# A change to a kernel

A Trainium2 kernel in Tile for eight cores. Each change is traced through the code before it is run; then its result is given, and at the end why.

## The inputs

From the reference program:

~~~python
kernel_name = 'mk_adaln_d1_jaxref_r4_f7cf9a'
~~~

The reference program's inputs, by name, type and shape, before any split over the cores:

~~~text
L0_attn_x: bfloat16 [4, 1024, 512]
L0_attn_ln1_g: bfloat16 [512]
L0_attn_ln1_b: bfloat16 [512]
L0_attn_ln2_g: bfloat16 [512]
L0_attn_ln2_b: bfloat16 [512]
L0_attn_tm_w: bfloat16 [512]
L0_attn_tm_u: bfloat16 [512]
L0_attn_tm_mu_r: bfloat16 [512]
L0_attn_tm_mu_k: bfloat16 [512]
L0_attn_tm_mu_v: bfloat16 [512]
L0_attn_tm_Wr: bfloat16 [512, 512]
L0_attn_tm_Wk: bfloat16 [512, 512]
L0_attn_tm_Wv: bfloat16 [512, 512]
L0_attn_tm_Wout: bfloat16 [512, 512]
L0_attn_cm_mu_r: bfloat16 [512]
L0_attn_cm_mu_k: bfloat16 [512]
L0_attn_cm_Wr: bfloat16 [512, 512]
L0_attn_cm_Wk: bfloat16 [512, 512]
L0_attn_cm_Wv: bfloat16 [512, 512]
L0_ffn_Wr: bfloat16 [8, 512]
L0_ffn_Wg: bfloat16 [8, 352, 512]
L0_ffn_Wu: bfloat16 [8, 352, 512]
L0_ffn_Wd: bfloat16 [8, 512, 352]
L0_ffn_Wsg: bfloat16 [704, 512]
L0_ffn_Wsu: bfloat16 [704, 512]
L0_ffn_Wsd: bfloat16 [512, 704]
L0_c: bfloat16 [4, 512]
L0_wmod: bfloat16 [512, 3072]
~~~

## The kernel

This version passes the check below. Parts that the changes do not touch are left out, as marked.

~~~python
import concourse.bass as bass
import concourse.tile as tile
from concourse import mybir
from concourse.libnrt import PhysicalAddress
from concourse.replica_groups import get_dma_mask_from_physical, logical_to_physical_core_id
BF = mybir.dt.bfloat16
F16 = mybir.dt.float16
F32 = mybir.dt.float32
I32 = mybir.dt.int32
U16 = mybir.dt.uint16
ALU = mybir.AluOpType
ACTF = mybir.ActivationFunctionType
AXX = mybir.AxisListType.X
ET = mybir.EngineType
AX = ("core_a", "core_b", "hbm")
AB = ("core_a", "core_b")
EPS = 1e-5
GROUPS = [list(range(8))]
R = 126
FT = [(0, 128), (128, 128), (256, 96)]
TW = ("tm_Wr", "tm_Wk", "tm_Wv", "tm_Wout", "cm_Wr", "cm_Wk", "cm_Wv")
def input_shard_spec():
    s = {"L0_attn_x": (AB, None, None)}
    for w in TW:
        s["L0_attn_" + w] = (AB, "hbm")
    for w in ("Wg", "Wu", "Wd"):
        s["L0_ffn_" + w] = (AX, None, None)
    s["L0_ffn_Wsg"] = ("hbm", AB)
    s["L0_ffn_Wsu"] = ("hbm", AB)
    s["L0_ffn_Wsd"] = (AB, "hbm")
    return s
def kernel(tc, ins, outs):
    nc = tc.nc
    out = outs[0]
    A = lambda n: ins["L0_attn_" + n]
    Fw = lambda n: ins["L0_ffn_" + n]
    V, S, G, PE, SP = nc.vector, nc.scalar, nc.gpsimd, nc.tensor, nc.sync
    import contextlib
    es = contextlib.ExitStack()
    with es:
        pool = lambda n, b=1: es.enter_context(tc.sbuf_pool(name=n, bufs=b))
        cp, wp, ap_, kp = pool("const"), pool("wts"), pool("act"), pool("work", 2)
        ps = es.enter_context(tc.psum_pool(name="ps", bufs=3))
        pt_cm = tc.psum_pool(name="pt", bufs=1)
        pt = pt_cm.__enter__()
        ep_cm = tc.sbuf_pool(name="early", bufs=1)
        ep = ep_cm.__enter__()
        mm = lambda: ps.tile([128, 512], F32, tag="mm", name="mm")
        ma = lambda: pt.tile([128, 512], F32, tag="ma", name="ma", bufs=2)
        tq = lambda: pt.tile([128, 1024], BF, tag="ma", name="tq", bufs=2)
        mb = lambda: pt.tile([128, 512], F32, tag="mb", name="mb", bufs=1)
        tp = lambda: pt.tile([128, 1024], BF, tag="tp", name="tp", bufs=2)
        man = contextlib.ExitStack()
        man.enter_context(tc.manual_schedule(engines={ET.PE, ET.Activation, ET.DVE, ET.Pool}))
        big = lambda i: ap_.tile([128, 4112], BF, tag=f"big{i}", name=f"big{i}")
        nat1 = ep.tile([128, 1792], BF, tag="nat", name="nat1")[:].rearrange("p (i n) -> p i n", i=7)
# ... lines 57 to 60 left out
        S.dma_start(out=wm[:, :, 512:1024], in_=wmod[:, :, 512:1024])
        S.dma_start(out=wm[:, :, 0:512], in_=wmod[:, :, 0:512])
        vrowA = kp.tile([6, 512], BF, tag="r2", name="vrowA")
        vrowB = kp.tile([12, 512], BF, tag="t2", name="vrowB")
        cown = kp.tile([1, 512], BF, tag="z", name="cown")
        xhr = kp.tile([2, 512], BF, tag="z", name="xhr")
        call = kp.tile([4, 512], BF, tag="t2", name="call")
        pid = nc.sync.partition_id()
        SP.dma_start(out=cown[:], in_=ins["L0_c"][bass.ds(pid // 2, 1), :])
        x_sb = ap_.tile([128, 4, 512], BF, name="x_sb")
# ... lines 71 to 81 left out
        ns = ap_.tile([128, 2052], BF, tag="xa", name="ns")
# ... lines 83 to 88 left out
        wms = ep.tile([128, 4, 256], BF, name="wms")
        SP.dma_start(out=wms[:], in_=wmod[:, :, bass.ds(pid * 256 + 1024, 256)])
        natm = ep.tile([88, 2, 4, 512], BF, name="natm")
        for i, w in enumerate(("Wg", "Wu")):
            SP.dma_start(out=natm[:, i], in_=Fw(w)[0, :, :].rearrange("(a p) n -> p a n", p=88))
        zerob = cp.tile([128, 128], BF, name="zerob")
        G.memset(zerob[:], 0.0)
        ident = cp.tile([128, 128], BF, name="ident")
# ... lines 97 to 102 left out
        mhalf = cp.tile([128, 8], F32, name="mhalf")
        G.memset(mhalf[:], -0.5)
        onesm = cp.tile([128, 128], BF, name="onesm")
        G.memset(onesm[:], 1.0 / 512)
        mtab = cp.tile([128, 8, 5], F32, name="mtab")
# ... lines 108 to 111 left out
        masks = cp.tile([128, 5], F32, name="masks")
# ... lines 113 to 117 left out
        s_bc = ep.tile([128, 512], BF, name="s_bc")
        a_bc = ep.tile([128, 512], BF, name="a_bc")
        onesb = cp.tile([128, 128], BF, name="onesb")
        G.memset(onesb[:], 1.0)
        tri = cp.tile([128, 128], BF, name="tri")
# ... lines 123 to 126 left out
        iota8 = cp.tile([128, 8], F32, name="iota8")
        io(iota8[:], [[1, 8]], base=0, channel_multiplier=0)
        it16 = cp.tile([128, 8, 16], F16, name="it16")
        io(it16[:], [[0, 8], [1, 16]], base=0, channel_multiplier=0)
        it64 = cp.tile([128, 64], F16, name="it64")
        io(it64[:], [[16, 64]], base=0, channel_multiplier=0)
        val4 = cp.tile([128, 2], F32, name="val4")
        io(val4[:], [[512, 2]], base=0, channel_multiplier=4)
        ebase = cp.tile([128, 16], F32, name="ebase")
        G.memset(ebase[:], 2.718281828459045)
        pidx = cp.tile([128, 1], I32, name="pidx")
        io(pidx[:], [[0, 1]], base=0, channel_multiplier=1)
        plo = cp.tile([128, 2], I32, name="plo")
        plof = cp.tile([128, 2], F32, name="plof")
        Qm = cp.tile([128, 128], F16, name="Qm")
        R8 = cp.tile([128, 8], F32, name="R8")
        def consts_v():
            V.tensor_scalar(plo[:, 0:1], pidx[:], 15, None, ALU.bitwise_and)
            V.tensor_scalar(plo[:, 1:2], pidx[:], 4, None, ALU.arith_shift_right)
            V.tensor_copy(plof[:], plo[:])
            V.tensor_scalar(Qm[:], it16[:].rearrange("p a b -> p (a b)"), plof[:, 0:1], None, ALU.is_equal)
            V.tensor_scalar(R8[:], iota8[:], plof[:, 1:2], None, ALU.is_equal)
        src1 = ep.tile([128, 3, 256], BF, name="src1")
        src2 = ep.tile([128, 1024], BF, name="src2")
        src3 = ep.tile([128, 1096], BF, name="src3")
        src4 = wp.tile([128, 2848], BF, name="src4")
        src5 = wp.tile([128, 1536], BF, name="src5")
        dst1 = wp.tile([128, 8, 768], BF, name="dst1")
        dst2 = wp.tile([128, 8, 1024], BF, name="dst2")
        dst3 = wp.tile([128, 8, 1096], BF, name="dst3")
        dst4 = wp.tile([128, 8, 2848], BF, name="dst4")
        dst5 = wp.tile([128, 8, 1536], BF, name="dst5")
        def fill(n, t):
            p = t()
            for _ in range(n):
                PE.matmul(p[:], zerob[:], x_sb[:, 0, :], start=True, stop=True)
        def src_1():
            p = tp()
            for i in range(3):
                for j in range(2):
                    PE.transpose(p[:, (i * 2 + j) * 128:(i * 2 + j + 1) * 128], nat1[:, i, j * 128:(j + 1) * 128], ident[:])
            S.copy(src1[:].rearrange("p a b -> p (a b)"), p[:, 0:768])
        def src_2():
            p = tp()
            for i in range(4):
                for j in range(2):
                    PE.transpose(p[:, (i * 2 + j) * 128:(i * 2 + j + 1) * 128], nat1[:, 3 + i, j * 128:(j + 1) * 128], ident[:])
            S.copy(src2[:], p[:])
            return load_natd()
        def load_natd():
            t = ep.tile([128, 1792], BF, tag="nat", name="natd")[:, 0:1408].rearrange("p (a n) -> p a n", a=4)
            SP.dma_start(out=t, in_=Fw("Wd")[0, :, :].rearrange("(a p) n -> p a n", p=128))
            return t
# ... lines 180 to 192 left out
        def src_3c(p, q, pm):
            S.copy(src3[:, 0:704], p[:, 0:704])
            S.copy(src3[:, 704:960], q[:, 0:256])
            S.copy(src3[0:96, 960:1088], q[0:96, 256:384])
            S.copy(src3[:, 1088:1096], pm[:, 0:8])
        def src_4(i, k2_, eng):
            p = tp()
            for kk in range(2):
                k = k2_ * 2 + kk
                for a in range(4):
                    PE.transpose(p[:, kk * 352 + a * 88:kk * 352 + (a + 1) * 88], natm[:, i, a, k * 128:(k + 1) * 128], ident[0:88, 0:88])
            (S.copy if eng == "S" else V.tensor_copy)(src4[:, i * 1408 + k2_ * 704:i * 1408 + (k2_ + 1) * 704], p[:, 0:704])
        def src_5(f, eng):
            f0, fn = FT[f]
            p = tp()
            for dt in range(4):
                PE.transpose(p[0:fn, dt * 128:(dt + 1) * 128], natd[:, dt, f0:f0 + fn], ident[:])
            (S.copy if eng == "S" else V.tensor_copy)(src5[0:fn, f * 512:(f + 1) * 512], p[0:fn, 0:512])
# ... lines 211 to 213 left out
        warm = cp.tile([128, 1], F32, name="warm")
        S.activation(warm[:], mhalf[:, 0:1], ACTF.Sigmoid)
        src_1()
        ccol = cp.tile([128, 4, 5], F32, name="ccol")
        vcA = cp.tile([128, 4, 6], F32, name="vcA")
        xhc = cp.tile([128, 4, 2], F32, name="xhc")
        vcB = cp.tile([128, 4, 4], F32, name="vcB")
        wrT = cp.tile([128, 4, 8], BF, name="wrT")
        def c_own():
            pv = tp()
            for k in range(4):
                PE.transpose(pv[:, 2 * k:2 * k + 1], cown[:, k * 128:(k + 1) * 128], ident[0:1, 0:1])
            V.tensor_copy(ccol[:, :, 4], pv[:, 0:8:2])
            S.activation(sg[:, :, 4], ccol[:, :, 4], ACTF.Sigmoid)
            V.tensor_mul(sc[:, :, 4], sg[:, :, 4], ccol[:, :, 4])
            V.tensor_copy(scb[:], sc[:, :, 4:5].to_broadcast([128, 4, 128]))
        def c_all():
            pv = tp()
            for k in range(4):
                PE.transpose(pv[:, 4 * k:4 * k + 4], call[:, k * 128:(k + 1) * 128], ident[0:4, 0:4])
            V.tensor_copy(ccol[:, :, 0:4], pv[:, 0:16].rearrange("p (k v) -> p k v", k=4))
            S.activation(sg[:, :, 0:4], ccol[:, :, 0:4], ACTF.Sigmoid)
            V.tensor_mul(sc[:, :, 0:4], sg[:, :, 0:4], ccol[:, :, 0:4])
        def vecs_a():
            pv = tp()
            for k in range(4):
                PE.transpose(pv[:, k * 6:k * 6 + 6], vrowA[:, k * 128:(k + 1) * 128], ident[0:6, 0:6])
            V.tensor_copy(vcA[:], pv[:, 0:24].rearrange("p (k v) -> p k v", k=4))
            V.tensor_scalar(ub[:], vcA[:, :, 5], 18.420680743952367, None, ALU.add)
        def halo_cols():
            pv = tp()
            for k in range(4):
                PE.transpose(pv[:, k * 2:k * 2 + 2], xhr[:, k * 128:(k + 1) * 128], ident[0:2, 0:2])
            V.tensor_copy(xhc[:], pv[:, 0:8].rearrange("p (k v) -> p k v", k=4))
        def vecs_b():
            pv = tp()
            for k in range(4):
                PE.transpose(pv[:, k * 12:k * 12 + 12], vrowB[:, k * 128:(k + 1) * 128], ident[0:12, 0:12])
            V.tensor_copy(vcB[:], pv[:, 0:48].rearrange("p (k v) -> p k v", k=4)[:, :, 0:4])
            V.tensor_copy(wrT[:], pv[:, 0:48].rearrange("p (k v) -> p k v", k=4)[:, :, 4:12])
        def vc(name, k):
            if name in vecA:
                i = vecA.index(name)
                return vcA[:, k, i:i + 1]
            i = vecB.index(name)
            return vcB[:, k, i:i + 1]
        ub = cp.tile([128, 4], F32, name="ub")
        def lhs1(w, ct, dt):
            o = w * 256 + (ct % 2) * 128
            return dst1[:, dt * 2 + ct // 2, o:o + 128]
        def lhs2(w, ct, dt):
            o = w * 256 + (ct % 2) * 128
            return dst2[:, dt * 2 + ct // 2, o:o + 128]
        def row2(w, ct):
            o = w * 256 + (ct % 2) * 128
            return dst2[:, ct // 2:8:2, o:o + 128]
        r4 = lambda p: p[:].rearrange("p (a b) -> p a b", a=4)
        cc_cm = tc.collective(replica_groups=GROUPS, shared_outs=[dst1[:], dst2[:], dst3[:], dst4[:], dst5[:]], sems=10)
        cc1 = cc_cm.__enter__()
        def gather(i, d, s_):
            sap = s_[:].rearrange("p a b -> p (a b)") if len(s_.shape) == 3 else s_[:]
            inc = cc1.remote_dma_broadcast_einops(d[:], sap, remote_sem=cc1.sems[i], repeat="R p f -> S p R f",
                                                  local_sem=cc1.sems[5 + i])
            cc1.wait_inc(cc1.sems[5 + i], G.remote_dma_broadcast_local_sem_inc, acquire_for_writing=[s_[:]])
            cc1.wait_inc(cc1.sems[i], inc, acquire=[d[:]])
        gather(0, dst1, src1)
        sg = cp.tile([128, 4, 5], F32, name="sg")
        sc = cp.tile([128, 4, 5], BF, name="sc")
        scb = cp.tile([128, 4, 128], BF, name="scb")
        def mod_row(src):
            p = mm()
            for k in range(4):
                PE.matmul(p[:], scb[:, k, :], src[:, k, :], start=(k == 0), stop=(k == 3))
            return p
        def mod_cols():
            pv = tp()
            for i, t in enumerate((s_bc, a_bc)):
                for k in range(4):
                    PE.transpose(pv[:, (i * 4 + k) * 2:(i * 4 + k) * 2 + 1], t[0:1, k * 128:(k + 1) * 128], ident[0:1, 0:1])
            V.tensor_copy(mcol[:, 0:8], pv[:, 0:16:2])
        def newstat():
            mv = kp.tile([128, 2, 2], F32, tag="mv", bufs=4, name="mv")
            rs = kp.tile([128, 2], F32, tag="rs", bufs=4, name="rs")
            return mv, rs
        def bn(st_, u, src):
            st = kp.tile([128, 6], F32, tag="st", bufs=6, name="st")
            V.bn_stats(st[:], src)
            V.bn_aggr(st_[0][:, u, :], st[:])
        def powr(dst, src, n):
            G.tensor_scalar(dst, src, EPS, None, ALU.add)
            G.tensor_tensor(dst, dst, mhalf[:, 0:n], ALU.pow)
        def rstd(st_):
            powr(st_[1][:], st_[0][:, :, 1], 2)
        def apply(st_, u, dst, src, eng):
            mv, rs = st_
            if eng == "S":
                nm = kp.tile([128, 1], F32, tag="nm", bufs=4, name="nm")
                V.scalar_tensor_tensor(nm[:], mv[:, u, 0:1], -1.0, rs[:, u:u + 1], ALU.mult, ALU.mult)
                S.activation(dst, src, ACTF.Identity, bias=nm[:], scale=rs[:, u:u + 1])
            else:
                V.tensor_scalar(dst, src, mv[:, u, 0:1], rs[:, u:u + 1], ALU.subtract, ALU.mult)
        class Halo:
            def __init__(self, src, n):
                self.src, self.n = src, n
            def sums(self):
                n = self.n
                e = kp.tile([128, 4, 4], F32, tag="he", name="he")[:, :, 0:2 * n]
                hl = kp.tile([128, 2, 4, 4], BF, tag="hl", name="hl")[:, :, :, 0:2 * n]
                V.tensor_copy(e[:, :, 0:n], self.src)
                V.tensor_mul(e[:, :, n:2 * n], self.src, self.src)
                V.tensor_copy(hl[:, 0], e)
                V.tensor_sub(hl[:, 1], e, hl[:, 0])
                self.hl = hl
            def sums_pe(self):
                n = self.n
                self.p = mm()
                for i in range(2):
                    for k in range(4):
                        PE.matmul(self.p[:, 0:2 * n], onesm[:], self.hl[:, i, k, :], start=(i == 0 and k == 0), stop=(i == 1 and k == 3))
            def stat(self):
                n = self.n
                self.m = kp.tile([128, 4], F32, tag="hm_", name="hm_")
                V.tensor_copy(self.m[:, 0:2 * n], self.p[:, 0:2 * n])
                q = kp.tile([128, 2], F32, tag="hq", name="hq")
                V.tensor_mul(q[:, 0:n], self.m[:, 0:n], self.m[:, 0:n])
                V.tensor_sub(q[:, 0:n], self.m[:, n:2 * n], q[:, 0:n])
                powr(q[:, 0:n], q[:, 0:n], n)
                self.q = q
                z = kp.tile([128, 4, 2], F32, tag="hz", name="hz")
                V.tensor_sub(z[:, :, 0:n], self.src, self.m[:, 0:n].unsqueeze(1).to_broadcast([128, 4, n]))
                self.z = z
            def out(self, dst, sc_, of_):
                n, z = self.n, self.z
                V.tensor_mul(z[:, :, 0:n], z[:, :, 0:n], self.q[:, 0:n].unsqueeze(1).to_broadcast([128, 4, n]))
                V.tensor_mul(z[:, :, 0:n], z[:, :, 0:n], sc_.to_broadcast([128, 4, n]))
                V.tensor_add(dst, z[:, :, 0:n], of_.to_broadcast([128, 4, n]))
        def transposed(pz, z, u):
            for k in range(4):
                PE.transpose(pz[:, k * 256 + u * 128:k * 256 + (u + 1) * 128], z[:, k * 128:(k + 1) * 128], ident[:])
        h_sb = ap_.tile([128, 4, 512], BF, tag="h_sb", name="h_sb")
        hT = ap_.tile([128, 4, 514], BF, tag="hT", name="hT")
        xa = ap_.tile([128, 2052], BF, tag="xa", name="xa")[:, 0:2048].rearrange("p (t d) -> p t d", t=4)
        h2T = ap_.tile([128, 2052], BF, tag="h2T", name="h2T")[:].rearrange("p (k n) -> p k n", k=4)
        hraw = cp.tile([128, 4, 2], F32, name="hraw")
        zt2 = lambda: kp.tile([128, 2, 512], BF, tag="z", name="z", bufs=2)
        zt = cp.tile([128, 4, 2], F32, name="zt")
        xah = cp.tile([128, 4, 1], F32, name="xah")
        zh = cp.tile([128, 4, 1], F32, name="zh")
        hz_ = lambda g: h_sb[:, 2 * g:2 * g + 2, :]
        def evac(dst, pz, sc_, of_):
            for k in range(4):
                S.activation(dst(k), pz[:, k * 256:(k + 1) * 256], ACTF.Identity, bias=of_(k), scale=sc_(k))
        def mixes(dsts, srcT, mus, lo, n, soff, ways):
            dl = kp.tile([128, 4, 258], BF, tag="dl", name="dl")
            cur = [srcT[:, k, lo + soff:lo + soff + n] for k in range(4)]
            prv = [srcT[:, k, lo + soff - 1:lo + soff - 1 + n] for k in range(4)]
            def one(i, k):
                d, mu, way = dsts[i], mus[i], ways[i]
                if i == 0:
                    V.tensor_sub(dl[:, k, 0:n], cur[k], prv[k])
                if way == "G":
                    S.activation(d[:, k, lo:lo + n], dl[:, k, 0:n], ACTF.Identity, scale=vc(mu, k))
                    G.tensor_tensor(d[:, k, lo:lo + n], d[:, k, lo:lo + n], prv[k], ALU.add)
                elif way == "S":
                    S.activation(d[:, k, lo:lo + n], dl[:, k, 0:n], ACTF.Identity, scale=vc(mu, k))
                    V.tensor_add(d[:, k, lo:lo + n], d[:, k, lo:lo + n], prv[k])
                else:
                    V.scalar_tensor_tensor(d[:, k, lo:lo + n], dl[:, k, 0:n], vc(mu, k), prv[k], ALU.mult, ALU.add)
            return [[(lambda i=i, k=k: one(i, k)) for k in range(4)] for i in range(len(dsts))]
        def run(l):
            for f in l:
                f()
        def rkv_pe(g, dt):
            lo, n = (0, 257) if g == 0 else (257, 256)
            pr, pk, pv_ = mm(), mm(), ma() if g == 0 and dt in (1, 2) else mb()
            for w, p, src in ((1, pk, xk), (0, pr, xr), (2, pv_, xv)):
                for ct in range(4):
                    PE.matmul(p[:, 0:n], lhs1(w, ct, dt), src[:, ct, lo:lo + n], start=(ct == 0), stop=(ct == 3))
            return pr, pk, pv_
        def rkv_post(g, dt, ps_):
            lo, n = (0, 257) if g == 0 else (257, 256)
            pr, pk, pv_ = ps_
            ks_ = kp.tile([128, 257], BF, tag="sk", name="sk")
            S.activation(ks_[:, 0:n], pk[:, 0:n], ACTF.Sigmoid, bias=ub[:, dt:dt + 1])
            rs_ = kp.tile([128, 257], BF, tag="sr", name="sr")
            S.activation(rs_[:, 0:n], pr[:, 0:n], ACTF.Sigmoid)
            vs_ = kp.tile([128, 257], BF, tag="sv", name="sv")
            V.tensor_mul(vs_[:, 0:n], pv_[:, 0:n], ks_[:, 0:n])
            V.tensor_mul(rw[:, dt, lo:lo + n], vs_[:, 0:n], rs_[:, 0:n])
        def rkv(g, dt):
            rkv_post(g, dt, rkv_pe(g, dt))
        def wout(g):
            pp = []
            for u in range(2):
                tt = g * 2 + u
                p = ma()
                PE.matmul(p[:], ident[:], h_sb[:, tt, :], start=True, stop=False)
                for ct in range(4):
                    PE.matmul(r4(p), rw[:, ct, 1 + tt * 128:129 + tt * 128], row2(0, ct), start=False, stop=(ct == 3))
                pp.append(p)
            return pp
        def wout_halo():
            p = mm()
            for dt in range(4):
                for ct in range(4):
                    PE.matmul(p[:, dt:dt + 1], lhs2(0, ct, dt), rw[:, ct, 0:1], start=(ct == 0), stop=(ct == 3))
            V.tensor_add(xah[:, :, 0], hraw[:, :, 1], p[:, 0:4])
        ga = cp.tile([128, 512], BF, name="ga")
        gb = cp.tile([128, 512], BF, name="gb")
        def late_a():
            mr = cp.tile([128, 8, 2, 4], F32, name="mr")
            V.tensor_mul(mr[:], dst3[:, :, 1088:1096].rearrange("p r (t b) -> p r t b", t=2),
                         masks[:, 1:5].unsqueeze(1).unsqueeze(1).to_broadcast([128, 8, 2, 4]))
            mv_ = cp.tile([128, 16], F32, name="mvl")
# ... lines 428 to 430 left out
            gs = cp.tile([128, 16], F32, name="gs")
# ... lines 432 to 436 left out
            V.tensor_copy(mcol[:, 16:20], mv_[:, 12:16])
            return mv_
        def late_dg(mv_, o):
            dgs = []
            for k in range(4):
                dg = kp.tile([128, 128], BF, tag="dA", name="dg", bufs=4)
                V.tensor_scalar(dg[:], ident[:], mv_[:, o + k:o + k + 1], None, ALU.mult)
                dgs.append(dg)
            return dgs
        def late_row(dst, dgs):
            p = mm()
            for k in range(4):
                PE.matmul(p[:, k * 128:(k + 1) * 128], onesb[:], dgs[k][:], start=True, stop=True)
            S.copy(dst[:], p[:])
        k2 = ap_.tile([128, 4, 514], BF, tag="hT", name="k2")
        def s2_base(g):
            for tt in (2 * g, 2 * g + 1):
                G.tensor_tensor(xa[:, tt, :], xa[:, tt, :], ga[:], ALU.mult)
                G.tensor_tensor(xa[:, tt, :], xa[:, tt, :], x_sb[:, tt, :], ALU.add)
        def s2_k(g, dt):
            lo = g * 256
            p = mm()
            for ct in range(4):
                PE.matmul(p[:, 0:256], lhs2(2, ct, dt), xk[:, ct, lo:lo + 256], start=(ct == 0), stop=(ct == 3))
            rk = kp.tile([128, 256], BF, tag="rk", name="rk")
            S.activation(rk[:], p[:, 0:256], ACTF.Relu)
            V.tensor_mul(k2[:, dt, lo:lo + 256], rk[:], rk[:])
        def s2_r(tt):
            p = mm()
            for ct in range(4):
                PE.matmul(r4(p), xr[:, ct, tt * 128:(tt + 1) * 128], row2(1, ct), start=(ct == 0), stop=(ct == 3))
            r2 = kp.tile([128, 512], BF, tag="r2", name="r2")
            S.activation(r2[:], p[:], ACTF.Sigmoid)
            V.tensor_mul(r2[:], r2[:], ga[:])
            return r2
        def s2_v(tt, r2):
            p = mm()
            for ct in range(4):
                PE.matmul(r4(p), k2[:, ct, tt * 128:(tt + 1) * 128], row2(3, ct), start=(ct == 0), stop=(ct == 3))
            t = kp.tile([128, 512], BF, tag="t2", name="t2")
            V.tensor_mul(t[:], p[:], r2[:])
            V.tensor_add(x1[:, tt, :], t[:], xa[:, tt, :])
        rt = [dict(), dict()]
        t_ = lambda g, shape, dt_, name: ap_.tile(shape, dt_, name=f"{name}{g}")
        def r_logits(g):
            p = mm()
            for u in range(2):
                for k in range(4):
                    PE.matmul(p[:, u * 8:u * 8 + 8], hms[g][:, u * 128:(u + 1) * 128, k], wrT[:, k, :], start=(k == 0), stop=(k == 3))
            m8 = t_(g, [128, 2, 8], F32, "m8")
            ix = t_(g, [128, 2, 8], mybir.dt.uint32, "ix")
            for u in range(2):
                V.max(m8[:, u, :], p[:, u * 8:u * 8 + 8])
            for u in range(2):
                V.max_index(ix[:, u, :], m8[:, u, :], p[:, u * 8:u * 8 + 8])
            ixf = t_(g, [128, 2, 2], F32, "ixf")
            V.tensor_copy(ixf[:], ix[:, :, 0:2].rearrange("p u c -> p c u"))
            M = t_(g, [128, 2, 2, 8], BF, "M")
            V.tensor_tensor(M[:].rearrange("p c u e -> p (c u) e"), iota8[:].unsqueeze(1).to_broadcast([128, 4, 8]),
                            ixf[:].rearrange("p c u -> p (c u)").unsqueeze(2).to_broadcast([128, 4, 8]), ALU.is_equal)
            Ms = t_(g, [128, 2, 8], BF, "Ms")
            V.tensor_add(Ms[:], M[:, 0], M[:, 1])
            rt[g].update(m8=m8, ixf=ixf, M=M, Ms=Ms)
        def r_slots(g):
            ms = rt[g]["Ms"]
            p = mm()
            PE.matmul(p[:, 0:8], tri[:], ms[:, 0, :], start=True, stop=True)
            PE.matmul(p[:, 8:16], onesb[:], ms[:, 0, :], start=True, stop=False)
            PE.matmul(p[:, 8:16], tri[:], ms[:, 1, :], start=False, stop=True)
            PE.matmul(p[:, 16:24], onesb[:], ms[:, 0, :], start=True, stop=False)
            PE.matmul(p[:, 16:24], onesb[:], ms[:, 1, :], start=False, stop=True)
            sm_ = t_(g, [128, 2, 2, 8], F32, "smk")
            V.tensor_tensor(sm_[:], rt[g]["M"][:], p[:, 0:16].rearrange("p (u e) -> p u e", u=2).unsqueeze(1).to_broadcast([128, 2, 2, 8]), ALU.mult)
            cnt = t_(g, [128, 9], F32, "cnt")
            V.tensor_scalar(cnt[:, 0:8], p[:, 16:24], 1.0, float(R), ALU.max, ALU.min)
            pos = t_(g, [128, 4], F32, "pos")
            V.reduce_sum(pos[:], sm_[:].rearrange("p c u e -> p (c u) e"), axis=AXX)
            V.reduce_max(cnt[:, 8:9], p[:, 16:24], axis=AXX)
            ov = t_(g, [128, 4], F32, "ov")
            V.tensor_scalar(ov[:], pos[:], R - 0.5, 4096.0, ALU.is_ge, ALU.mult)
            sl = t_(g, [128, 4], F32, "sl")
            V.scalar_tensor_tensor(sl[:], rt[g]["ixf"][:].rearrange("p c u -> p (c u)"), 128.0, pos[:], ALU.mult, ALU.add)
            rt[g]["cnt"] = cnt
            if g == 1:
                V.tensor_max(cnt[:], cnt[:], rt[0]["cnt"][:])
            V.tensor_add(sl[:], sl[:], ov[:])
            if g == 1:
                cnti = t_(g, [128, 9], I32, "cnti")
                V.tensor_copy(cnti[:], cnt[:])
                rt[0]["cnti"] = cnti
            si = t_(g, [128, 4], I32, "si")
            V.tensor_copy(si[:], sl[:])
            V.tensor_scalar(si[:], si[:], 15, None, ALU.bitwise_and)
            lo = t_(g, [128, 4], F32, "lo")
            V.tensor_copy(lo[:], si[:])
            hi = t_(g, [128, 4], F32, "hi")
            V.tensor_sub(hi[:], sl[:], lo[:])
            rt[g].update(sl=sl, lo=lo, hi=hi)
        def r_lists(g):
            p = mm()
            for j in range(4):
                a = kp.tile([128, 128], F16, tag="dA", name="dA", bufs=4)
                V.tensor_scalar(a[:], it16[:].rearrange("p a b -> p (a b)"), rt[g]["lo"][:, j:j + 1], None, ALU.is_equal)
                b = kp.tile([128, 64], F16, tag="dB", name="dB", bufs=4)
                V.tensor_scalar(b[:], it64[:], rt[g]["hi"][:, j:j + 1], val4[:, j % 2:j % 2 + 1], ALU.is_equal, ALU.mult)
                PE.matmul(p[:, 0:64], a[:], b[:], start=(j == 0), stop=(j == 3))
            idx = cp.tile([128, 64], U16, name=f"idx{g}")
            V.tensor_copy(idx[:], p[:, 0:64])
            rt[g]["idx"] = idx
        def r_picks(g, p):
            sl = rt[g]["sl"]
            ia = t_(g, [128, 4], F32, "ia")
            V.tensor_scalar(ia[:], sl[:], 511.5, None, ALU.is_lt)
            sb_ = t_(g, [128, 4], F32, "sb")
            V.tensor_scalar(sb_[:], sl[:], 1023.0, -638.0, ALU.min, ALU.add)
            q = t_(g, [128, 2, 4], F32, "pq")
            V.scalar_tensor_tensor(q[:, 0], sl[:], -126.0, ia[:], ALU.add, ALU.mult)
            ib = t_(g, [128, 4], F32, "ib")
            V.tensor_scalar(ib[:], sl[:], 511.5, None, ALU.is_gt)
            V.tensor_mul(q[:, 1], sb_[:], ib[:])
            V.tensor_scalar(q[:], q[:], 126.0, 2.0, ALU.add, ALU.mult)
            rb = t_(g, [128, 8, 8], F16, "rb")
            V.tensor_mul(rb[:], q[:].rearrange("p a b -> p (a b)").unsqueeze(2).to_broadcast([128, 8, 8]), R8[:].unsqueeze(1).to_broadcast([128, 8, 8]))
            PE.matmul(p[:, 0:64], Qm[:], rb[:].rearrange("p a b -> p (a b)"), start=True, stop=True)
            pidx_ = t_(g, [128, 64], U16, "pidx")
            V.tensor_copy(pidx_[:], p[:, 0:64])
            rt[g]["pidx"] = pidx_
        def r_exp(g):
            m8 = rt[g]["m8"]
            d = t_(g, [128, 2, 8], F32, "dd")
            V.tensor_sub(d[:], m8[:], m8[:, :, 0:1].to_broadcast([128, 2, 8]))
            e1 = t_(g, [128, 2, 8], F32, "e1")
            G.tensor_tensor(e1[:].rearrange("p u e -> p (u e)"), ebase[:], d[:].rearrange("p u e -> p (u e)"), ALU.pow)
            rt[g]["e1"] = e1
        def r_weights(g):
            e1 = rt[g]["e1"]
            sm2 = t_(g, [128, 2], F32, "sm2")
            V.reduce_sum(sm2[:], e1[:], axis=AXX)
            V.reciprocal(sm2[:], sm2[:])
            w = t_(g, [128, 2, 2], F32, "w")
            V.tensor_mul(w[:], e1[:, :, 0:2], sm2[:].unsqueeze(2).to_broadcast([128, 2, 2]))
            rt[g]["w"] = w
        def overflow(rr, fp):
            flag = nc.values_load(rr[0]["cnti"][0:1, 8:9], engines=[ET.PE, ET.Activation, ET.DVE], min_val=0, max_val=512,
                                  skip_runtime_bounds_check_because="a count of the 512 tokens of a core")
            with tc.If(flag > R):
                for g in range(2):
                    dense(g, rr[g], fp, (bases, x1)[g])
        def dense(g, r, fp, base):
                hm = hms[g]
                wf = fp.tile([128, 2, 8], F32, tag="wf", name="wf")
                wg = fp.tile([128, 2, 8], F32, tag="wg", name="wg")
                V.tensor_mul(wf[:], r["M"][:, 0], r["w"][:, :, 0:1].to_broadcast([128, 2, 8]))
                V.tensor_mul(wg[:], r["M"][:, 1], r["w"][:, :, 1:2].to_broadcast([128, 2, 8]))
                V.tensor_add(wf[:], wf[:], wg[:])
                acc = [kp.tile([128, 512], F32, tag="dl", name="acc") for u in range(2)]
                for u in range(2):
                    V.memset(acc[u][:], 0.0)
                for e in range(8):
                    gu = fp.tile([128, 3, 256], BF, tag="fgu", name="fgu")
                    for f, (f0, fn) in enumerate(FT):
                        pg, pu = mm(), mm()
                        for k in range(4):
                            PE.matmul(pg[0:fn, 0:256], dst4[:, e, k * 352 + f0:k * 352 + f0 + fn], hm[:, :, k], start=(k == 0), stop=(k == 3))
                        for k in range(4):
                            PE.matmul(pu[0:fn, 0:256], dst4[:, e, 1408 + k * 352 + f0:1408 + k * 352 + f0 + fn], hm[:, :, k], start=(k == 0), stop=(k == 3))
                        sl = fp.tile([128, 256], BF, tag="fsl", name="fsl")
                        S.activation(sl[0:fn, :], pg[0:fn, 0:256], ACTF.Silu)
                        V.tensor_mul(gu[0:fn, f, :], sl[0:fn, :], pu[0:fn, 0:256])
                    for u in range(2):
                        p = mm()
                        for f, (f0, fn) in enumerate(FT):
                            PE.matmul(p[:], gu[0:fn, f, u * 128:(u + 1) * 128], dst5[0:fn, e, f * 512:(f + 1) * 512], start=(f == 0), stop=(f == 2))
                        V.scalar_tensor_tensor(acc[u][:], p[:], wf[:, u, e:e + 1], acc[u][:], ALU.mult, ALU.add)
                for u in range(2):
                    V.tensor_mul(acc[u][:], acc[u][:], gb[:])
                    V.tensor_add(base[:, g * 2 + u, :], base[:, g * 2 + u, :], acc[u][:])
                V.memset(r["w"][:], 0.0)
        def shared(g):
            hm = hms[g]
            gu = w1[:, 4096:5632].rearrange("p (h f n) -> p h f n", h=2, f=3)
            def up_pe(hh, f):
                f0, fn = FT[f]
                pp = mm()
                for j in range(2):
                    for k in range(4):
                        PE.matmul(pp[0:fn, j * 256:(j + 1) * 256], dst3[:, k * 2 + hh, j * 352 + f0:j * 352 + f0 + fn], hm[:, :, k], start=(k == 0), stop=(k == 3))
                return pp
            def up_post(hh, f, pp):
                f0, fn = FT[f]
                sl = late.tile([128, 256], BF, tag="sl", name="sl", bufs=2)
                S.activation(sl[0:fn, :], pp[0:fn, 0:256], ACTF.Silu)
                V.tensor_mul(gu[0:fn, hh, f, :], sl[0:fn, :], pp[0:fn, 256:512])
            def down(u):
                tt = g * 2 + u
                p = mm()
                for hh in range(2):
                    for f, (f0, fn) in enumerate(FT):
                        PE.matmul(r4(p), gu[0:fn, hh, f, u * 128:(u + 1) * 128], dst3[0:fn, hh:8:2, 704 + f * 128:704 + (f + 1) * 128],
                                  start=(hh == 0 and f == 0), stop=(hh == 1 and f == 2))
                t = kp.tile([128, 512], BF, tag="t2", name="t2")
                V.tensor_mul(t[:], p[:], gb[:])
                V.tensor_add(bases[:, tt, :], t[:], x1[:, tt, :])
            hf = [(hh, f) for hh in range(2) for f in range(3)]
            return (lambda i: up_pe(*hf[i])), (lambda i, pp: up_post(*hf[i], pp)), down
        def gather_e(e2):
            hg = late.tile([128, 2, 256, 4], BF, tag="hg", name="hg", bufs=2)
            for g in range(2):
                G.indirect_copy(hg[:, g, 0:255, :], hms[g], rt[g]["idx"][:, e2 * 16:(e2 + 1) * 16], i_know_this_is_slow=True)
            return hg
        def up_e(e, hgp, set_):
            n = nc.values_load(rt[0]["cnti"][0:1, e:e + 1], engines=[ET.PE], min_val=1, max_val=R,
                               skip_runtime_bounds_check_because="clamped to 1..R by max and min")
            r0, r1 = PE.shape_register(2 * e), PE.shape_register(2 * e + 1)
            PE.move_shape([r0, r1], [[(4, n), (1024, 2)], [(1, n), (128, 2)]])
            ba, bb, bc = set_
            o2 = lambda b, i: b[:, i * 256:(i + 1) * 256].rearrange("p (g n) -> p g n", g=2)[:, :, 0:R]
            hg = hgp[:, :, (e % 2) * 128:(e % 2) * 128 + R, :]
            for j in range(2):
                for f, (f0, fn) in enumerate(FT):
                    o = o2((ba, bb)[j], f) if f < 2 else o2(bc, j)
                    for k in range(4):
                        PE.matmul(o.shape_from_register(r1),
                                  dst4[:, e, j * 1408 + k * 352 + f0:j * 1408 + k * 352 + f0 + 128],
                                  hg[:, :, :, k].shape_from_register(r0), start=(k == 0), stop=(k == 3))
            sl = late.tile([128, 768], BF, tag="esl", name="esl", bufs=2)
            gu = late.tile([128, 768], BF, tag="egu", name="egu", bufs=2)
            S.activation(sl[:, 0:512], ba[:], ACTF.Silu)
            S.activation(sl[:, 512:768], bc[:, 0:256], ACTF.Silu)
            V.tensor_mul(gu[:, 0:512], sl[:, 0:512], bb[:])
            V.tensor_mul(gu[:, 512:768], sl[:, 512:768], bc[:, 256:512])
            return gu, r1, o2
        def down_e(e, gu, r1, o2):
            for dt in range(4):
                for f, (f0, fn) in enumerate(FT):
                    PE.matmul(o2(py[dt // 2], dt % 2).shape_from_register(r1),
                              dst5[:, e, f * 512 + dt * 128:f * 512 + (dt + 1) * 128],
                              o2(gu, f).shape_from_register(r1), start=(f == 0), stop=(f == 2))
            for i in range(2):
                V.tensor_scalar(y[:, :, 0, e * 128:e * 128 + R, i], o2(py[0], i), mcol[:, 16 + i:17 + i], None, ALU.mult)
                S.activation(y[:, :, 1, e * 128:e * 128 + R, i], o2(py[1], i), ACTF.Identity, scale=mcol[:, 18 + i:19 + i])
        def picks(g, grp):
            for j in range(2):
                G.indirect_copy(ysel[g][:, grp, j], y[:, g, j, grp * 512:(grp + 1) * 512, :],
                                rt[g]["pidx"][:, grp * 32:(grp + 1) * 32], i_know_this_is_slow=True)
        def combine(tt):
            g, u = tt // 2, tt % 2
            pp = []
            for c in range(2):
                p = mm()
                o = (c * 2 + u) * 128
                for k in range(4):
                    for grp in range(2):
                        PE.matmul(p[:, k * 128:(k + 1) * 128], ysel[g][:, grp, k // 2, o:o + 128, k % 2], ident[:], start=(grp == 0), stop=(grp == 1))
                pp.append(p)
            w = rt[g]["w"]
            t = kp.tile([128, 512], F32, tag="dl", name="cmb")
            V.scalar_tensor_tensor(t[:], pp[0][:], w[:, u, 0:1], bases[:, tt, :], ALU.mult, ALU.add)
            V.scalar_tensor_tensor(outT[tt], pp[1][:], w[:, u, 1:2], t[:], ALU.mult, ALU.add)
        mcol = cp.tile([128, 20], F32, name="mcol")
        xrk = big(0)[:].rearrange("p (a k n) -> p a k n", a=2, k=4)
        xr, xk = xrk[:, 0], xrk[:, 1]
        xsrc = lambda g: [x_sb[:, g * 2 + u, :] for u in range(2)]
        hsrc = lambda g: [h_sb[:, g * 2 + u, :] for u in range(2)]
        c_own()
# ... lines 702 to 707 left out
        pa = mod_row(wm[:, :, 512:1024])
        S.activation(a_bc[:], pa[:], ACTF.Identity, bias=1.0)
        for u in range(2):
            bn(st0[1], u, xsrc(1)[u])
        rstd(st0[1])
        apply(st0[0], 1, hsrc(0)[1], xsrc(0)[1], "S")
        apply(st0[0], 0, hsrc(0)[0], xsrc(0)[0], "V")
        halo_cols()
        H0 = Halo(xhc[:], 2)
# ... lines 717 to 721 left out
        for u in range(2):
            apply(st0[1], u, hsrc(1)[u], xsrc(1)[u], "V")
        H0.stat()
        add_s(0)
# ... lines 726 to 737 left out
        add_s(1)
        z10 = zt2()
        for u in range(2):
            apply(st1[0], u, z10[:, u], hsrc(0)[u], "V")
        H1.stat()
        gather(1, dst2, src2)
        vecs_a()
        s3 = src_3()
        pz0 = tp()
        for u in range(2):
            transposed(pz0, z10[:, u], u)
        for u in range(2):
            bn(st1[1], u, hsrc(1)[u])
        rstd(st1[1])
        g1_ = lambda k: vc("ln1_g", k)
        b1_ = lambda k: vc("ln1_b", k)
        evac(lambda k: hT[:, k, 2:258], pz0, g1_, b1_)
        H1.out(zt[:], vcA[:, :, 0:1], vcA[:, :, 1:2])
        V.tensor_scalar(hT[:, :, 0:2], zt[:], maskc, None, ALU.mult)
# ... lines 757 to 762 left out
        run(m0[0][0:2])
        z11 = zt2()
        for u in range(2):
            apply(st1[1], u, z11[:, u], hsrc(1)[u], "V")
        run(m0[0][2:4])
        pz1 = tp()
        for u in range(2):
            transposed(pz1, z11[:, u], u)
        run(m0[2])
        src_4(0, 0, "S")
        evac(lambda k: hT[:, k, 258:514], pz1, g1_, b1_)
        run(m0[1])
        src_4(0, 1, "S")
# ... lines 776 to 808 left out
        q12 = rkv_pe(1, 2)
        z20 = zt2()
        apply(st2[0], 1, z20[:, 1], pp0[1][:], "S")
        apply(st2[0], 0, z20[:, 0], pp0[0][:], "V")
        rkv_post(1, 2, q12)
        H2.out(zh[:], vcB[:, :, 0:1], vcB[:, :, 1:2])
        V.tensor_scalar(h2T[:, :, 0:1], zh[:], maskc, None, ALU.mult)
        q13 = rkv_pe(1, 3)
        dgb = late_dg(mvl, 12)
        pz0 = tp()
        for u in range(2):
            transposed(pz0, z20[:, u], u)
        late_row(gb, dgb)
        g2_ = lambda k: vc("ln2_g", k)
        b2_ = lambda k: vc("ln2_b", k)
        rkv_post(1, 3, q13)
        evac(lambda k: h2T[:, k, 1:257], pz0, g2_, b2_)
        for u in range(2):
            S.copy(xa[:, u, :], pp0[u][:])
        fill(5, mb)
        pp1 = wout(1)
        N2 = ("cm_mu_k", "cm_mu_r")
        n0 = mixes((xk, xr), h2T, N2, 0, 256, 1, "VG")
        run(n0[0])
        run(n0[1])
        for u in range(2):
            bn(st2[1], u, pp1[u][:])
        rstd(st2[1])
        for dt in range(4):
            s2_k(0, dt)
        s2_base(0)
        z21 = zt2()
        apply(st2[1], 1, z21[:, 1], pp1[1][:], "S")
        apply(st2[1], 0, z21[:, 0], pp1[0][:], "V")
        r20 = [s2_r(tt) for tt in (0, 1)]
        pz1 = tp()
        for u in range(2):
            transposed(pz1, z21[:, u], u)
        fill(6, mb)
        evac(lambda k: h2T[:, k, 257:513], pz1, g2_, b2_)
        for u in range(2):
            S.copy(xa[:, 2 + u, :], pp1[u][:])
        ep_cm.__exit__(None, None, None)
        late = es.enter_context(tc.sbuf_pool(name="late", bufs=1))
        w1 = wp.tile([128, 8, 768], BF, tag="dst1", name="w1")[:].rearrange("p a b -> p (a b)")
        x1 = w1[:, 0:2048].rearrange("p (t d) -> p t d", t=4)
        hms = [w1[:, 2048 + 1024 * g:3072 + 1024 * g].rearrange("p (n k) -> p n k", k=4) for g in range(2)]
        land = nc.dram_tensor("land", [8, 4, 128, 512], BF)
        bases = ap_.tile([128, 4, 512], BF, tag="h_sb", name="bases")
        st3 = [newstat() for g in range(2)]
        n1 = mixes((xk, xr), h2T, N2, 256, 256, 1, "VG")
        run(n1[0])
        for tt in (0, 1):
            s2_v(tt, r20[tt])
        run(n1[1])
        for dt in range(4):
            s2_k(1, dt)
        s2_base(1)
        for u in range(2):
            bn(st3[0], u, x1[:, u, :])
        rstd(st3[0])
        r21 = [s2_r(tt) for tt in (2, 3)]
        z30 = zt2()
        apply(st3[0], 1, z30[:, 1], x1[:, 1, :], "S")
        apply(st3[0], 0, z30[:, 0], x1[:, 0, :], "V")
        c3 = lambda k: mcol[:, 12 + k:13 + k]
        b3 = lambda k: mcol[:, 8 + k:9 + k]
        for tt in (2, 3):
            s2_v(tt, r21[tt - 2])
        pz0 = tp()
        for u in range(2):
            transposed(pz0, z30[:, u], u)
        evac(lambda k: hms[0][:, :, k], pz0, c3, b3)
        for u in range(2):
            bn(st3[1], u, x1[:, 2 + u, :])
        rstd(st3[1])
        upe0, upo0, down0 = shared(0)
        r_logits(0)
        z31 = zt2()
        apply(st3[1], 1, z31[:, 1], x1[:, 3, :], "S")
        apply(st3[1], 0, z31[:, 0], x1[:, 2, :], "V")
        r_slots(0)
        pz1 = tp()
        for u in range(2):
            transposed(pz1, z31[:, u], u)
        r_exp(0)
        sq = [upe0(0), upe0(1)]
        evac(lambda k: hms[1][:, :, k], pz1, c3, b3)
        r_lists(0)
        r_logits(1)
        r_exp(1)
        pt_cm.__exit__(None, None, None)
        pb = es.enter_context(tc.psum_pool(name="pb", bufs=1))
        set0 = [pb.tile([128, 512], F32, name=f"set{i}") for i in range(3)]
        py = [pb.tile([128, 512], F32, name=f"py{i}") for i in range(2)]
        for b in set0 + py:
            PE.matmul(b[:], zerob[:], x_sb[:, 0, :], start=True, stop=True)
        r_slots(1)
        for i in range(2):
            upo0(i, sq[i])
        r_lists(1)
        hgs = [gather_e(0)]
        for i in range(2, 6):
            upo0(i, upe0(i))
        for g in range(2):
            r_weights(g)
        overflow(rt, late)
        outA = ap_.tile([128, 2052], BF, tag="xa", name="outA")
        outT = [outA[:, t * 512:(t + 1) * 512] for t in range(4)]
        y = wp.tile([128, 8, 1024], BF, tag="dst2", name="y")[:].rearrange("p e n -> p (e n)").rearrange("p (g j n i) -> p g j n i", g=2, j=2, i=2)
        ysel = [big(g)[:, 0:4096].rearrange("p (a j n i) -> p a j n i", a=2, j=2, i=2) for g in range(2)]
        sets = [set0, [mm() for i in range(3)]]
        for b in sets[1]:
            PE.matmul(b[:], zerob[:], x_sb[:, 0, :], start=True, stop=True)
        for g in range(2):
            for j in range(2):
                G.memset(y[:, g, j].rearrange("p (e n) i -> p e n i", e=8)[:, :, R:128, :], 0.0)
        of = out[:, :, :].rearrange("b t d -> (b t) d").rearrange("(r t p) d -> r t p d", r=8, t=4)
        prev = None
        for e in range(8):
            if e % 2 == 0 and e < 6:
                hgs.append(gather_e(e // 2 + 1))
            if e == 6:
                picks(0, 0)
                picks(1, 0)
            cur = up_e(e, hgs[e // 2], sets[e % 2])
            if e == 0:
                r_picks(0, py[0])
                r_picks(1, py[1])
            if prev is not None:
                down_e(e - 1, *prev)
            prev = cur
        down_e(7, *prev)
        cc_cm.__exit__(None, None, None)
        with tc.collective(replica_groups=GROUPS, shared_outs=[land[:, :, :, :]], sems=4) as cc:
            def send(g):
                for arm in tc.SwitchCoreId([ET.Pool, ET.SP]):
                    rank = arm.logical % 8
# ... lines 947 to 980 left out
~~~

## The check

Each version is built for the chip and then run in the instruction-level simulator with its race detector on. The run must end, and the outputs must be finite and agree with the reference within bounds. A version can fail by a data race, a semaphore race, a deadlock, NaN or inf, wrong values, a read of memory that it has not written, or a refusal by the build. The simulator fills memory that was never written with NaN and refuses most reads of bytes that still belong to an earlier tile. Tile gives a tile its slot at its first write; tiles of one tag take their slots in the order in which the code first writes them, while other ready work may be reordered; a deadlock over slots is found when the kernel is built.

## Change 1, to the kernel above

~~~diff
--- before.py
+++ after.py
@@ -543,7 +543,7 @@
             idx = cp.tile([128, 64], U16, name=f"idx{g}")
             V.tensor_copy(idx[:], p[:, 0:64])
             rt[g]["idx"] = idx
-        def r_picks(g, p):
+        def r_picks(g):
             sl = rt[g]["sl"]
             ia = t_(g, [128, 4], F32, "ia")
             V.tensor_scalar(ia[:], sl[:], 511.5, None, ALU.is_lt)
@@ -557,10 +557,14 @@
             V.tensor_scalar(q[:], q[:], 126.0, 2.0, ALU.add, ALU.mult)
             rb = t_(g, [128, 8, 8], F16, "rb")
             V.tensor_mul(rb[:], q[:].rearrange("p a b -> p (a b)").unsqueeze(2).to_broadcast([128, 8, 8]), R8[:].unsqueeze(1).to_broadcast([128, 8, 8]))
-            PE.matmul(p[:, 0:64], Qm[:], rb[:].rearrange("p a b -> p (a b)"), start=True, stop=True)
-            pidx_ = t_(g, [128, 64], U16, "pidx")
-            V.tensor_copy(pidx_[:], p[:, 0:64])
-            rt[g]["pidx"] = pidx_
+            rt[g]["rb"] = rb
+        def r_picks_pe(p):
+            for g in range(2):
+                PE.matmul(p[:, g * 64:g * 64 + 64], Qm[:], rt[g]["rb"][:].rearrange("p a b -> p (a b)"), start=True, stop=True)
+            pidx_ = cp.tile([128, 128], U16, name="pidxs")
+            V.tensor_copy(pidx_[:], p[:, 0:128])
+            for g in range(2):
+                rt[g]["pidx"] = pidx_[:, g * 64:g * 64 + 64]
         def r_exp(g):
             m8 = rt[g]["m8"]
             d = t_(g, [128, 2, 8], F32, "dd")
@@ -615,9 +619,9 @@
         def shared(g):
             hm = hms[g]
             gu = w1[:, 4096:5632].rearrange("p (h f n) -> p h f n", h=2, f=3)
-            def up_pe(hh, f):
+            def up_pe(hh, f, t):
                 f0, fn = FT[f]
-                pp = mm()
+                pp = t()
                 for j in range(2):
                     for k in range(4):
                         PE.matmul(pp[0:fn, j * 256:(j + 1) * 256], dst3[:, k * 2 + hh, j * 352 + f0:j * 352 + f0 + fn], hm[:, :, k], start=(k == 0), stop=(k == 3))
@@ -638,7 +642,7 @@
                 V.tensor_mul(t[:], p[:], gb[:])
                 V.tensor_add(bases[:, tt, :], t[:], x1[:, tt, :])
             hf = [(hh, f) for hh in range(2) for f in range(3)]
-            return (lambda i: up_pe(*hf[i])), (lambda i, pp: up_post(*hf[i], pp)), down
+            return (lambda i, t=mm: up_pe(*hf[i], t)), (lambda i, pp: up_post(*hf[i], pp)), down
         def gather_e(e2):
             hg = late.tile([128, 2, 256, 4], BF, tag="hg", name="hg", bufs=2)
             for g in range(2):
@@ -825,7 +829,7 @@
         evac(lambda k: h2T[:, k, 1:257], pz0, g2_, b2_)
         for u in range(2):
             S.copy(xa[:, u, :], pp0[u][:])
-        fill(5, mb)
+        fill(13, mm)
         pp1 = wout(1)
         N2 = ("cm_mu_k", "cm_mu_r")
         n0 = mixes((xk, xr), h2T, N2, 0, 256, 1, "VG")
@@ -868,58 +872,65 @@
             bn(st3[0], u, x1[:, u, :])
         rstd(st3[0])
         r21 = [s2_r(tt) for tt in (2, 3)]
-        z30 = zt2()
-        apply(st3[0], 1, z30[:, 1], x1[:, 1, :], "S")
-        apply(st3[0], 0, z30[:, 0], x1[:, 0, :], "V")
+        S.activation(warm[:], mhalf[:, 0:1], ACTF.Silu)
         c3 = lambda k: mcol[:, 12 + k:13 + k]
         b3 = lambda k: mcol[:, 8 + k:9 + k]
         for tt in (2, 3):
             s2_v(tt, r21[tt - 2])
+        fill(5, mm)
+        z30 = zt2()
+        apply(st3[0], 1, z30[:, 1], x1[:, 1, :], "S")
+        apply(st3[0], 0, z30[:, 0], x1[:, 0, :], "V")
         pz0 = tp()
         for u in range(2):
             transposed(pz0, z30[:, u], u)
-        evac(lambda k: hms[0][:, :, k], pz0, c3, b3)
         for u in range(2):
             bn(st3[1], u, x1[:, 2 + u, :])
         rstd(st3[1])
+        evac(lambda k: hms[0][:, :, k], pz0, c3, b3)
         upe0, upo0, down0 = shared(0)
-        r_logits(0)
+        tpf = lambda: pt.tile([128, 512], F32, tag="tp", name="tpf", bufs=2)
+        fill(7, mm)
         z31 = zt2()
         apply(st3[1], 1, z31[:, 1], x1[:, 3, :], "S")
         apply(st3[1], 0, z31[:, 0], x1[:, 2, :], "V")
-        r_slots(0)
+        r_logits(0)
+        q = [upe0(0, ma)]
         pz1 = tp()
         for u in range(2):
             transposed(pz1, z31[:, u], u)
         r_exp(0)
-        sq = [upe0(0), upe0(1)]
         evac(lambda k: hms[1][:, :, k], pz1, c3, b3)
+        r_slots(0)
+        q += [upe0(1, ma), upe0(2, mb)]
         r_lists(0)
         r_logits(1)
         r_exp(1)
+        q += [upe0(3, tpf)]
+        upo0(0, q[0])
+        r_slots(1)
+        q += [upe0(4, tpf), upe0(5)]
+        upo0(1, q[1])
+        r_lists(1)
+        hgs = [gather_e(0)]
+        for i in range(2, 6):
+            upo0(i, q[i])
         pt_cm.__exit__(None, None, None)
         pb = es.enter_context(tc.psum_pool(name="pb", bufs=1))
         set0 = [pb.tile([128, 512], F32, name=f"set{i}") for i in range(3)]
         py = [pb.tile([128, 512], F32, name=f"py{i}") for i in range(2)]
-        for b in set0 + py:
+        sets = [set0, [mm() for i in range(3)]]
+        for b in sets[0] + py + sets[1]:
             PE.matmul(b[:], zerob[:], x_sb[:, 0, :], start=True, stop=True)
-        r_slots(1)
-        for i in range(2):
-            upo0(i, sq[i])
-        r_lists(1)
-        hgs = [gather_e(0)]
-        for i in range(2, 6):
-            upo0(i, upe0(i))
         for g in range(2):
             r_weights(g)
         overflow(rt, late)
+        for g in range(2):
+            r_picks(g)
         outA = ap_.tile([128, 2052], BF, tag="xa", name="outA")
         outT = [outA[:, t * 512:(t + 1) * 512] for t in range(4)]
         y = wp.tile([128, 8, 1024], BF, tag="dst2", name="y")[:].rearrange("p e n -> p (e n)").rearrange("p (g j n i) -> p g j n i", g=2, j=2, i=2)
         ysel = [big(g)[:, 0:4096].rearrange("p (a j n i) -> p a j n i", a=2, j=2, i=2) for g in range(2)]
-        sets = [set0, [mm() for i in range(3)]]
-        for b in sets[1]:
-            PE.matmul(b[:], zerob[:], x_sb[:, 0, :], start=True, stop=True)
         for g in range(2):
             for j in range(2):
                 G.memset(y[:, g, j].rearrange("p (e n) i -> p e n i", e=8)[:, :, R:128, :], 0.0)
@@ -932,9 +943,8 @@
                 picks(0, 0)
                 picks(1, 0)
             cur = up_e(e, hgs[e // 2], sets[e % 2])
-            if e == 0:
-                r_picks(0, py[0])
-                r_picks(1, py[1])
+            if e == 1:
+                r_picks_pe(py[0])
             if prev is not None:
                 down_e(e - 1, *prev)
             prev = cur
~~~

### Trace

1. Hunks in order.
 - `r_picks` drops its PSUM argument and stores `rb`. `r_picks_pe(p)` does two matmuls into `p[:, 0:64]` and `p[:, 64:128]`, then one copy into `pidxs` [128,128] U16 in `cp`.
 - `up_pe` takes a tile maker `t`, default `mm`.
 - `fill(5, mb)` becomes `fill(13, mm)`.
 - The tail of stage 2 is reordered: a Silu warm-up, `fill(5, mm)`, `fill(7, mm)`, z30 moved down, `r_logits(0)` and `r_slots(0)` moved.
 - The six up tiles move to tags ma, ma, mb, tp, tp, mm, all before `pt_cm.__exit__`.
 - `sets[1]` (three `mm()` tiles) and its zero matmuls move ahead of `overflow(rt, late)`.
 - `r_picks(g)` moves after `overflow`; `r_picks_pe(py[0])` runs at e == 1.

2. `r_picks_pe`. The matmul reads `Qm` and `rb`, both F16, the same operands as before. With g = 1 it writes columns 64..127 of py[0] with its own start flag. As the Trainium skill's PSUM page states, such a start clears the bank's written-bits and not its data, so columns 0..63 keep their values. Each group is one matmul, so nothing accumulates later onto the cleared bits. The copy reads 0:128, all written.

3. Users of `pidx`. `picks` takes `rt[g]["pidx"][:, grp * 32:(grp + 1) * 32]`, now a slice of a slice: for g = 1, grp = 1 that is columns 96..127, byte 192 of the row. The first call is at e == 6, and the name is set at e == 1. `down_e(0)` follows `r_picks_pe` in the same trip and overwrites py[0]; the tile framework tracks that write against the copy's read, since both name one tile. This place is clean.

4. The fills. Does `fill(13, mm)` find a slot? Tag mm has three (`bufs=3`). Before it come q13's pr and pk and the tile of `late_row(gb, dgb)`. `rkv_post(1, 3, q13)` is written ahead of the fill and reads pr and pk; `S.copy(dst[:], p[:])` reads the row. Each slot has its reader in front. The later fills of 5 and 7 follow `s2_v(tt, ...)`, whose `V.tensor_mul(t[:], p[:], r2[:])` frees its tile. A fill tile has no reader and goes free after its own matmuls.

5. The moved z30 and evac. z30 takes tag z (two slots); z20 was last read by its transposes, long before. `evac(... hms[0] ...)` now follows the bn of st3[1], and precedes `r_logits(0)`, the first reader of hms[0]. The Silu write to `warm` is a 1-column write to a tile that is still in `cp`, in range and not read in the printed lines.

6. The up tiles, by tag. ma: q[0], q[1] follow pp1, whose last readers are `S.copy(xa[:, 2 + u, :], pp1[u][:])`. mb: q[2] follows `fill(6, mb)`. tp: q[3] takes pz0's slot after evac to hms[0], and q[4] takes pz1's after evac to hms[1]; `tpf` is 512 F32 = 2048 bytes, equal to the 1024 BF of `tp`. mm: r_logits(0), r_slots(0), r_lists(0), r_logits(1), r_slots(1), q[5], r_lists(1). q[5] is the only long holder, and the others are read by V at once, so two slots rotate. `upo0(i, q[i])` for i = 2..5 precedes the exit of `pt`, so the pb banks have every reader ahead of them.

7. `gather_e(0)` needs idx0, idx1 and both hms; `r_lists(1)` and the hms[1] evac are above it. Order holds.

8. `sets[1]`. `sets = [set0, [mm() for i in range(3)]]` followed by `for b in sets[0] + py + sets[1]: PE.matmul(b[:], ...)` gives three mm tiles their slots at that first write. Slots held: 3 of 3. Who frees them? The last accessors are in `up_e(e, hgs[e // 2], sets[e % 2])` at e = 1, 3, 5, 7: the Silu activations, `V.tensor_mul(gu[:, 0:512], sl[:, 0:512], bb[:])` and `V.tensor_mul(gu[:, 512:768], sl[:, 512:768], bc[:, 256:512])` at e = 7.

9. What asks for an mm tile between those points? `overflow(rt, late)` comes next, and its body is traced whatever the flag will be: `with tc.If(flag > R)` calls `dense` for g = 0, 1. There, `pg, pu = mm(), mm()` is followed by `PE.matmul(pg[0:fn, 0:256], ...)`, and later `p = mm()`. With e = 0, f = 0, pg is the fourth mm tile while three are held. Its first write needs a release that comes only after up_e(7).

10. Can the later work go first? `man.enter_context(tc.manual_schedule(engines={ET.PE, ET.Activation, ET.DVE, ET.Pool}))` keeps PE, ACT and DVE in written order, with no exit of it in the printed lines above this point, and the If is scheduled as one unit. The expert loop's matmuls on PE sit behind the If's matmuls. So pg waits for up_e(7) and up_e(7) waits behind pg. Before the change the three `mm()` were written after `overflow`, with slots free for dense.

11. `r_picks` after `overflow` reads `sl`, which dense does not write, and `q` inside it is local, so the outer list is untouched. The `pidxs` space replaces two 128-byte tiles.

12. Forecast: the three slots of mm are taken ahead of the overflow block that needs mm itself, on every schedule that keeps the written order. No other fault was found in the printed lines. The build should find a slot deadlock.

Verdict before the run: it deadlocks (chance of passing: 4 in 100).

### Result

The version deadlocked.

~~~text
concourse.bass_interp.DeadlockException: Deadlock detected!
Tile hg_2488 (needed by I-2489, InstIndirectCopy from kernel.py::649) is waiting for a slot of tag 'hg' (without tag= or offset=, a tile's tag is its name) of pool 'late' (bufs=2); all of that tag's slots are held by hg_1466, hg_2377.
Tile mm_1527 (needed by I-1516, BassTileConditionalBlock from kernel.py::586) is waiting for a slot of tag 'mm' (without tag= or offset=, a tile's tag is its name) of pool 'ps' (bufs=3); all of that tag's slots are held by mm_1490, mm_1491, mm_1492.
If the tiles on a line above must be live at the same time, raise bufs= for their tag or give some of them another tag.
Core 0, ins I-2346, InstTensorScalarPtr from kernel.py::549 deadlocked waiting for instruction I-1516, BassTileConditionalBlock from kernel.py::586 to start in instruction I-2346
Core 0, ins I-2348, InstTensorScalarPtr from kernel.py::551 deadlocked waiting for instruction I-2346, InstTensorScalarPtr from kernel.py::549 to start in instruction I-2348
Core 0, ins I-2350, InstTensorScalarPtr from kernel.py::553 deadlocked waiting for instruction I-2346, InstTensorScalarPtr from kernel.py::549 to complete in instruction I-2350
Core 0, ins I-2350, InstTensorScalarPtr from kernel.py::553 deadlocked waiting for instruction I-2348, InstTensorScalarPtr from kernel.py::551 to start in instruction I-2350
Core 0, ins I-2352, InstTensorScalarPtr from kernel.py::555 deadlocked waiting for instruction I-2350, InstTensorScalarPtr from kernel.py::553 to start in instruction I-2352
Core 0, ins I-2353, InstTensorTensor from kernel.py::556 deadlocked waiting for instruction I-2352, InstTensorScalarPtr from kernel.py::555 to complete in instruction I-2353
Core 0, ins I-2353, InstTensorTensor from kernel.py::556 deadlocked waiting for instruction I-2348, InstTensorScalarPtr from kernel.py::551 to complete in instruction I-2353
[cut]
~~~

## Trying a fix

Steps 8 to 10 found this: mm_1490, mm_1491 and mm_1492 are the three tiles of `sets[1]`, and mm_1527 belongs to `dense` in the block I-1516. The hg_2488 wait follows from it. The `sets[1]` allocation and zeroing must come after `overflow(rt, late)`.

~~~diff
--- before.py
+++ after.py
@@ -920,10 +920,12 @@
         set0 = [pb.tile([128, 512], F32, name=f"set{i}") for i in range(3)]
         py = [pb.tile([128, 512], F32, name=f"py{i}") for i in range(2)]
-        sets = [set0, [mm() for i in range(3)]]
-        for b in sets[0] + py + sets[1]:
+        for b in set0 + py:
             PE.matmul(b[:], zerob[:], x_sb[:, 0, :], start=True, stop=True)
         for g in range(2):
             r_weights(g)
         overflow(rt, late)
+        sets = [set0, [mm() for i in range(3)]]
+        for b in sets[1]:
+            PE.matmul(b[:], zerob[:], x_sb[:, 0, :], start=True, stop=True)
         for g in range(2):
             r_picks(g)
~~~

The block again finds mm free: the last earlier users, `q[5]` and the tile of `r_lists(1)`, are read above it. The three long holders start after it, as in the passing kernel. The five pb tiles still replace ma, mb and tp, two plus one plus two banks, with readers in front. What could remain is a fault hidden by the deadlock in the moved up tiles or `pidxs`, or one in a left-out line. Chance of passing: 87 in 100.

The patched version passed the check.

The run confirms that the build now finds a slot of `mm` for `dense` and that the outputs agree; the patched version was not run on a chip. The patch cures the fault for the check. It gives up only the early zeroing of `sets[1]`, which again waits for `overflow`; the rest of the change stays. The `mm()` requests in `dense` are the other end of the conflict and another possible place to mend.

## Why change 1 failed

The deciding rule, from the message and the code: a block written between a tag's first writes and its last readers cannot take a slot of that full tag when those readers are kept behind the block. `overflow` always builds its `tc.If` body, whatever the flag will be. Before the change, the late writing of `sets[1]` protected `dense`: no long holder of `mm` stood ahead of it.

On a chip. The build stops while the instructions are being ordered, so no program exists and nothing reaches a chip.

The trace in hindsight. The forecast was right. Steps 8 to 10 decided it, and they hold. Step 10 leans partly on left-out lines, since an earlier exit of `man` could stand among them; the message settles the ordering on Vector, the engine of the multiplies at e = 7 that step 8 names, by showing `r_picks` waiting for the conditional block to start. The trace did not foresee the `hg` line, likely a consequence of the same stall.

To carry over. When tiles whose last readers stand behind a conditional block get their first writes ahead of it, count the slots of their tag and every request for that tag inside the block, even when the branch is not expected to run.
